# A change to a kernel

A Trainium2 kernel in raw Bass. Each change is traced through the code before it is run; then its result is given, and at the end why.

## The reference

~~~python
import numpy as np
import jax
import jax.numpy as jnp
def _softmax(x, axis=-1):
    return jax.nn.softmax(x, axis=axis)
def _gelu(x):
    return jax.nn.gelu(x, approximate=True)
def _silu(x):
    return jax.nn.silu(x)
def _sigmoid(x):
    return jax.nn.sigmoid(x)
def _layernorm(x, axis=-1, eps=1e-05):
    m = jnp.mean(x, axis=axis, keepdims=True)
    v = jnp.var(x, axis=axis, keepdims=True)
    return (x - m) / jnp.sqrt(v + eps)
def _scatter_add(tgt, idx, src, axis=0):
    return tgt.at[idx].add(src)
def _segment_sum(src, seg, n):
    return jax.ops.segment_sum(src, seg, n)
kernel_name = 'mk_adaln_d1_jaxref_r8_88c12a'
def setup_inputs(seed: int=0):
    np.random.seed(seed)
    _w = jnp.asarray
    def _L0_attn_setup():
        import math
        import jax, jax.numpy as jnp
        import numpy as np
        B, T, D = (2, 256, 256)
        NH, NKV = (32, 8)
        HD = D // NH
        key = jax.random.key(seed)
        kx, kq, kk, kv, ko = jax.random.split(key, 5)
        s = 1.0 / math.sqrt(D)
        return {'x': jax.random.normal(kx, (B, T, D), dtype=jnp.float32), 'wq': jax.random.normal(kq, (D, NH * HD), dtype=jnp.float32) * s, 'wk': jax.random.normal(kk, (D, NKV * HD), dtype=jnp.float32) * s, 'wv': jax.random.normal(kv, (D, NKV * HD), dtype=jnp.float32) * s, 'wo': jax.random.normal(ko, (NH * HD, D), dtype=jnp.float32) * s}
    _L0_attn_in = _L0_attn_setup()
    def _L0_ffn_setup():
        import jax, jax.numpy as jnp
        import numpy as np
        TOP_K = 4
        key = jax.random.key(seed)
        ks = jax.random.split(key, 8)
        B, S, D, E, H, HS = (2, 256, 256, 16, 128, 512)
        scaled = lambda k, shape, fan: jax.random.normal(k, shape, jnp.float32) * fan ** (-0.5)
        return {'x': jax.random.normal(ks[0], (B, S, D), jnp.float32), 'w_router': scaled(ks[1], (D, E), D), 'we1': scaled(ks[2], (E, D, H), D), 'we3': scaled(ks[3], (E, D, H), D), 'we2': scaled(ks[4], (E, H, D), H), 'ws1': scaled(ks[5], (D, HS), D), 'ws3': scaled(ks[6], (D, HS), D), 'ws2': scaled(ks[7], (HS, D), HS)}
    _L0_ffn_in = _L0_ffn_setup()
    _L0_c = _w((lambda *s: np.random.randn(*s).astype(np.float32) * 0.05)(2, 256))
    _L0_wmod = _w((lambda *s: np.random.randn(*s).astype(np.float32) * 0.05)(256, 6 * 256) * 256 ** (-0.5))
    _d = {'L0_attn_x': _L0_attn_in['x'], 'L0_attn_wq': _L0_attn_in['wq'], 'L0_attn_wk': _L0_attn_in['wk'], 'L0_attn_wv': _L0_attn_in['wv'], 'L0_attn_wo': _L0_attn_in['wo'], 'L0_ffn_w_router': _L0_ffn_in['w_router'], 'L0_ffn_we1': _L0_ffn_in['we1'], 'L0_ffn_we3': _L0_ffn_in['we3'], 'L0_ffn_we2': _L0_ffn_in['we2'], 'L0_ffn_ws1': _L0_ffn_in['ws1'], 'L0_ffn_ws3': _L0_ffn_in['ws3'], 'L0_ffn_ws2': _L0_ffn_in['ws2'], 'L0_c': _L0_c, 'L0_wmod': _L0_wmod}
    _x0 = _d['L0_attn_x']
    _d['L0_attn_x'] = jax.random.normal(jax.random.fold_in(jax.random.key(seed), 1), (2, 1024, 256), dtype=_x0.dtype)
    del _x0
    return _d
def reference(L0_attn_x, L0_attn_wq, L0_attn_wk, L0_attn_wv, L0_attn_wo, L0_ffn_w_router, L0_ffn_we1, L0_ffn_we3, L0_ffn_we2, L0_ffn_ws1, L0_ffn_ws3, L0_ffn_ws2, L0_c, L0_wmod):
    def _L0_attn_ref(x, wq, wk, wv, wo):
        import math
        import jax, jax.numpy as jnp
        import numpy as np
        B, T, D = (2, 256, 256)
        NH, NKV = (32, 8)
        HD = D // NH
        bsz, seqlen, _ = x.shape
        q = (x @ wq).reshape(bsz, seqlen, NH, HD).transpose(0, 2, 1, 3)
        k = (x @ wk).reshape(bsz, seqlen, NKV, HD).transpose(0, 2, 1, 3)
        v = (x @ wv).reshape(bsz, seqlen, NKV, HD).transpose(0, 2, 1, 3)
        rep = NH // NKV
        k = jnp.repeat(k, rep, axis=1)
        v = jnp.repeat(v, rep, axis=1)
        att = jnp.einsum('bhqd,bhkd->bhqk', q.astype(jnp.float32), k.astype(jnp.float32)) / math.sqrt(HD)
        mask = jnp.triu(jnp.ones((seqlen, seqlen), dtype=bool), k=1)
        att = jnp.where(mask[None, None, :, :], -jnp.inf, att)
        att = jax.nn.softmax(att, axis=-1)
        y = jnp.einsum('bhqk,bhkd->bhqd', att, v.astype(jnp.float32)).astype(q.dtype)
        y = y.transpose(0, 2, 1, 3).reshape(bsz, seqlen, NH * HD)
        return y @ wo
    def _L0_ffn_ref(x, w_router, we1, we3, we2, ws1, ws3, ws2):
        import jax, jax.numpy as jnp
        import numpy as np
        TOP_K = 4
        B, S, D = x.shape
        T = B * S
        E = w_router.shape[1]
        xt = x.reshape(T, D)
        probs = jax.nn.softmax(xt @ w_router, axis=-1)
        top_w, top_i = jax.lax.top_k(probs, TOP_K)
        top_w = top_w / jnp.sum(top_w, axis=-1, keepdims=True)
        cw = jnp.zeros((T, E), xt.dtype).at[jnp.arange(T)[:, None], top_i].add(top_w)
        g = jax.nn.silu(jnp.einsum('td,edh->teh', xt, we1)) * jnp.einsum('td,edh->teh', xt, we3)
        g = g * cw[:, :, None]
        moe_out = jnp.einsum('teh,ehd->td', g, we2)
        shared = jax.nn.silu(xt @ ws1) * (xt @ ws3) @ ws2
        k = TOP_K
        out = shared / (k + 1) + moe_out * (k / (k + 1))
        return out.reshape(B, S, D)
    x = L0_attn_x
    mod = (_silu(L0_c) @ L0_wmod).reshape(L0_c.shape[0], 6, 1, -1)
    sa, ca, ga, sb, cb, gb = (mod[:, 0], mod[:, 1], mod[:, 2], mod[:, 3], mod[:, 4], mod[:, 5])
    ga = (2 * (ga >= 0) - 1) * jnp.maximum(jnp.abs(ga), 0.25)
    gb = (2 * (gb >= 0) - 1) * jnp.maximum(jnp.abs(gb), 0.25)
    h = _layernorm(x, axis=-1) * (1 + ca) + sa
    x = x + ga * _L0_attn_ref(h, L0_attn_wq, L0_attn_wk, L0_attn_wv, L0_attn_wo)
    h = _layernorm(x, axis=-1) * (1 + cb) + sb
    x = x + gb * _L0_ffn_ref(h, L0_ffn_w_router, L0_ffn_we1, L0_ffn_we3, L0_ffn_we2, L0_ffn_ws1, L0_ffn_ws3, L0_ffn_ws2)
    return x
_drawn_inputs = setup_inputs
def setup_inputs(seed=0):
    import zlib
    import numpy as np
    out = dict(_drawn_inputs(seed))
    spreads = {}
    factors = {}
    for name, (base, spread) in spreads.items():
        noise = np.random.default_rng([zlib.crc32(name.encode()), seed]).standard_normal(out[name].shape)
        drawn = base * np.exp(spread * noise) if base else spread * noise
        out[name] = jnp.asarray(drawn.astype(out[name].dtype))
    for name, factor in factors.items():
        out[name] = (out[name] * factor).astype(out[name].dtype)
    return out
~~~

## The kernel

This version passes the check below. Parts that the changes do not touch are left out, as marked.

~~~python
from contextlib import ExitStack
import concourse.bass as bass
from concourse import mybir
F32 = mybir.dt.float32
F32R = mybir.dt.float32r
U32 = mybir.dt.uint32
ALU = mybir.AluOpType
ACT = mybir.ActivationFunctionType
AX = mybir.AxisListType
P = 128
B, T, D = 2, 1024, 256
NH, NKV, HD = 32, 8, 8
REP = NH // NKV
DC = D // P
TT = 512
TJ = TT // P
NT = B * T // P
NPASS = B * T // TT
GROUPS = B * NKV
TC = T // P
E, H, HS, TOPK = 16, 128, 512, 4
NE = E + HS // H
NEARLY = 4
NLATE = NE - NEARLY
WCOLS = DC * 2 * H + D
W13 = DC * 2 * H
EPS = 1e-5
SCALE = HD ** -0.5
LEAST = -3.0e38
MASKED = -1.0e30
PROD = 4 * HD
STACK = PROD + 2
STEPS = [(0, c, c * P) for c in range(TC // 2)] + [(1, c, max(0, c - TC // 2) * P) for c in range(TC)]
NSTEP = len(STEPS)
WIDE = [(P, (0, 2), (0, 4, 2), 0, 0, True), (2 * P, (0, 2), (2, 3, 1), 0, 2, False),
        (2 * P, (0, 2), (1, 2, 1), 0, 0, True), (4 * P, (0, 1), (4, 5, 1), 0, 1, False),
        (4 * P, (0, 1), (3, 4, 1), 0, 0, True), (4 * P, (1, 2), (4, 5, 1), 0, 1, False),
        (4 * P, (1, 2), (3, 4, 1), 0, 0, True), (P, (0, 2), (4, 8, 2), 4, 0, True),
        (2 * P, (0, 2), (6, 7, 1), 4, 2, False), (2 * P, (0, 2), (5, 6, 1), 4, 0, True),
        (4 * P, (0, 1), (7, 8, 1), 4, 0, True), (4 * P, (1, 2), (7, 8, 1), 4, 0, True)]
NARROW = [(hp, hh, i) for i in (5, 6, 7) for hh in range(2) for hp in range(2)]
NPAIR = len(WIDE)
SLOTS = 3
AHEAD = 6
NBUF = 3
LAG = 2
assert len(NARROW) == NPAIR and NSTEP == NPAIR and NSTEP % (LAG + 1) == 0
class Chain:
    def __init__(self, eng, sem, start):
        self.eng, self.sem, self.count, self.start = eng, sem, 0, start
    def link(self, ins):
        self.count += 1
        ins.then_inc(self.sem, 1)
        self.eng.wait_ge(self.sem, self.start + self.count)
def block_kernel(nc, x_in, wq_in, wk_in, wv_in, wo_in, wr_in, we1_in, we3_in, we2_in,
                 ws1_in, ws3_in, ws2_in, c_in, wmod_in, out):
    q_dram = nc.dram_tensor("q_parts", (2, GROUPS, 2 * HD, REP // 2, T), F32, kind="Internal").ap()
    k_dram = nc.dram_tensor("k_parts", (PROD, GROUPS, T), F32, kind="Internal").ap()
    m_dram = nc.dram_tensor("max_rows", (GROUPS, 2, REP * TC, 4, 32), F32, kind="Internal").ap()
    y_dram = nc.dram_tensor("y_sums", (GROUPS, P, T), F32, kind="Internal").ap()
    r_dram = nc.dram_tensor("row_reciprocals", (B, NH, T), F32, kind="Internal").ap()
# ... lines 62 to 64 left out
    with whole:
        def sb(stack, name, shape, dt):
            return stack.enter_context(nc.sbuf_tensor(name, shape, dt))
        def sem(name):
            return whole.enter_context(nc.semaphore(name))
        psum = whole.enter_context(nc.psum_tensor("psum", [P, 8, 512], F32))
        bank = [psum[:, i, :] for i in range(8)]
# ... lines 72 to 75 left out
        modc = sb(whole, "modc", [P, B, 2, DC, 2], F32)
        ident = sb(whole, "ident", [P, P], F32)
        wo_sb = sb(whole, "wo_sb", [P, DC, D], F32)
        wr_sb = sb(whole, "wr_sb", [P, DC, E], F32)
# ... lines 80 to 82 left out
        rstd = sb(whole, "rstd", [P, NT], F32)
        def settled(eng):
            eng.sem_inc(passed, 1)
        passed = sem("passed")
        def moments(dve, link, tile):
            settled(dve)
            for j in range(TJ):
                ins = dve.bn_stats(stats[:, tile + j, :], x_sb[:, tile + j, :])
            link(ins)
        def deviations(dve, link, b, sqrt_ready, sqrt_done):
            tiles = slice(b * TC, (b + 1) * TC)
            settled(dve)
            for j in range(b * TC, (b + 1) * TC):
                ins = dve.bn_aggr(mv[:, j, :], stats[:, j, :])
            link(ins)
            dve.tensor_scalar(sd[:, tiles], mv[:, tiles, 1], EPS, None, ALU.add).then_inc(sqrt_ready, 1)
            dve.wait_ge(sqrt_done, b + 1)
            link(dve.reciprocal(rstd[:, tiles], sd[:, tiles]))
        def square_roots(act, b, ready, done):
            tiles = slice(b * TC, (b + 1) * TC)
            act.wait_ge(ready, b + 1)
            act.activation(sd[:, tiles], sd[:, tiles], ACT.Sqrt).then_inc(done, 1)
        def normalise(dve, tile, xn):
            for j in range(TJ):
                ins = dve.tensor_scalar(xn[:, j, :], x_sb[:, tile + j, :], mv[:, tile + j, 0:1],
                                        rstd[:, bass.ds(tile + j, 1)], ALU.subtract, ALU.mult)
            return ins
        attn = ExitStack()
        qs = [sb(attn, f"qs{k}", [P, REP // 2, T], F32R) for k in range(NBUF)]
        ks = [sb(attn, f"ks{k}", [P, T], F32R) for k in range(NBUF)]
        ku = [sb(attn, f"ku{k}", [P, T], F32R) for k in range(NBUF)]
        v_aug = sb(attn, "v_aug", [P, GROUPS, TC, 32], F32)
        k_parts = sb(attn, "k_parts_sb", [NKV * HD, 2, 2, TT], F32)
        causal = sb(attn, "causal", [P, TT], F32)
        causal_r = sb(attn, "causal_r", [P, TT], F32R)
        ident_r = sb(attn, "ident_r", [P, P], F32R)
        l_sb = sb(attn, "l_sb", [P, T // 4], F32)
        consts2, v_ones = sem("consts2_ready"), sem("v_ones")
        stack_in = [sem(f"stacks_loaded_{k}") for k in range(NBUF)]
        LOADS = 16 * 8
        def load_stacks(eng, group):
            buf = group % NBUF
            for hp in range(2):
                for dup in range(2):
                    at = 64 * hp + 2 * HD * dup
                    eng.dma_start(qs[buf][at:at + 2 * HD].bitcast(F32), q_dram[hp, group]).then_inc(stack_in[buf], 16)
                for tile in (ku, ks):
                    eng.dma_start(tile[buf][64 * hp:64 * hp + PROD, :].bitcast(F32), k_dram[:, group, :]).then_inc(stack_in[buf], 16)
        pro = ExitStack()
        wq_sb = sb(pro, "wq_sb", [P, DC, NH * HD], F32)
        wq_turned = sb(pro, "wq_turned", [P, DC, 2, REP // 2 * HD, NKV], F32)
        wk_sb = sb(pro, "wk_sb", [P, DC, NKV * HD], F32)
        wv_sb = sb(pro, "wv_sb", [P, DC, NKV * HD], F32)
        wmod_sb = sb(pro, "wmod_sb", [P, DC, 6 * D], F32)
        c_sb = sb(pro, "c_sb", [P, DC, B], F32)
        c_rep = sb(pro, "c_rep", [P, DC, B, P], F32)
        g_rows = sb(pro, "g_rows", [P, 2, B, D], F32)
        g_sign = sb(pro, "g_sign", [P, 2, B, D], F32)
        g_size = sb(pro, "g_size", [P, 2, B, D], F32)
        xn = sb(pro, "xn", [P, 2, TJ, D], F32)
        h_t = sb(pro, "h_t", [P, 2, DC, TT], F32)
        q_parts = [w[:].rearrange("p e n -> p (e n)")[:, 0:2 * DC * TT].rearrange("p (a m t) -> p a m t", a=2, m=DC)
                   for w in (w_hi, w_lo)]
        c_in_s, wmod_s, wmod_g_s, wqkv_s, wor_s = sem("c_loaded"), sem("wmod_loaded"), sem("wmod_gates_loaded"), sem("wqkv_loaded"), sem("wo_wr_loaded")
        x_s = [sem(f"x_loaded_{k}") for k in range(2 * B)]
        wq_done = sem("wq_turned")
        gates_read, p1 = sem("gates_read"), sem("pool_chain1")
        consts_s, c_silu, c_repd = sem("consts_ready"), sem("c_silu"), sem("c_repeated")
        modc_mm, gate_mm, mod_done = sem("modc_mm"), sem("gate_mm"), sem("mod_done")
        d1 = sem("dve_chain1")
        var1, sqrt1, xn1 = sem("var1_ready"), sem("sqrt1_done"), sem("xn1_ready")
        xt_full, ht_ready = sem("xt_full"), sem("ht_ready")
        q_full, k_full, v_full = sem("q_full"), sem("k_full"), sem("v_full")
        hi_done, lo_done, v_done = sem("qk_high_done"), sem("qk_low_done"), sem("v_done")
        qk_out = [sem(f"qk_out_{k}") for k in range(2)]
        OUTS1 = 16 * (2 * DC + 4)
        zeros_s = sem("stacks_zeroed")
        MODCOLS = [1, 0, 4, 3]
        GATES = (2, 5)
        wmod_view = wmod_in.rearrange("(c p) n -> p c n", p=P)
        QKV = DC + 1
        with nc.Block() as block:
            @block.sync
            def _(sp):
                sp.dma_start(c_sb[:, :, 0], c_in[0, :].rearrange("(c p) -> p c", p=P),
                             allow_slow_non_contiguous=True).then_inc(c_in_s, 16)
                sp.dma_start(c_sb[:, :, 1], c_in[1, :].rearrange("(c p) -> p c", p=P),
                             allow_slow_non_contiguous=True).then_inc(c_in_s, 16)
                for g, which in enumerate(GATES):
                    sp.dma_start(wmod_sb[:, :, which * D:(which + 1) * D],
                                 wmod_view[:, :, which * D:(which + 1) * D]).then_inc(wmod_g_s, 16)
                for q in range(4):
# ... lines 175 to 183 left out
                for b in range(B):
                    for half in range(2):
                        n = 2 * b + half + 1
                        toks = slice(half * TT, (half + 1) * TT)
                        for m in range(DC):
                            sp.wait_ge(lo_done, QKV * n + m + 1)
                            for part in range(2):
                                rows = q_dram[m, b * NKV:(b + 1) * NKV, part * HD:(part + 1) * HD, :, toks]
                                sp.dma_start(rows.rearrange("g d h t -> (d h) g t"),
                                             q_parts[half][:, part, m, :].bitcast(F32)).then_inc(qk_out[half], 16)
                        sp.wait_ge(lo_done, QKV * n + QKV)
                        for part in range(2):
                            for dup in range(2):
                                row = (2 * part + dup) * HD
                                sp.dma_start(k_dram[row:row + HD, b * NKV:(b + 1) * NKV, toks].rearrange("d g t -> g d t"),
                                             k_parts[:, half, part, :]).then_inc(qk_out[half], 16)
                    if b == 0:
                        for half in range(2):
                            sp.wait_ge(qk_out[half], 16 + OUTS1)
                        sp.wait_ge(zeros_s, 3 * NBUF)
                        for group in range(NBUF):
                            load_stacks(sp, group)
                sp.wait_ge(wor_s, 32)
            @block.gpsimd
            def _(pool):
                pool.memset(ident[:], 0.0).then_inc(consts_s, 1)
                pool.wait_ge(consts_s, 1)
                pool.affine_select(out=ident[:, :], in_=ident[:, :], compare_op=ALU.not_equal, fill=1.0, base=0,
                                   pattern=[[-1, P]], channel_multiplier=1).then_inc(consts_s, 1)
                pool.memset(v_aug[:], 1.0).then_inc(v_ones, 1)
                for buf in range(NBUF):
                    for tile in (qs, ku, ks):
                        pool.memset(tile[buf][:].bitcast(F32), 0.0).then_inc(zeros_s, 1)
                pool.memset(causal[:], 0.0).then_inc(consts2, 1)
                pool.wait_ge(consts2, 1)
                pool.affine_select(out=causal[:, :], in_=causal[:, :], compare_op=ALU.is_ge, fill=MASKED,
                                   base=0, pattern=[[0, TT // P], [-1, P]], channel_multiplier=1).then_inc(consts2, 1)
                pool.wait_ge(consts2, 2)
                pool.tensor_copy(causal_r[:], causal[:])
                pool.wait_ge(consts_s, 2)
                pool.tensor_copy(ident_r[:], ident[:])
                chain = Chain(pool, p1, 0)
                pool.wait_ge(gates_read, 1)
                chain.link(pool.tensor_scalar(g_sign[:], g_rows[:], 0.0, 2.0, ALU.is_ge, ALU.mult))
                chain.link(pool.tensor_scalar(g_sign[:], g_sign[:], -1.0, None, ALU.add))
                chain.link(pool.tensor_tensor(out=g_size[:], in0=g_rows[:], in1=g_sign[:], op=ALU.mult))
                chain.link(pool.tensor_scalar(g_size[:], g_size[:], 0.25, None, ALU.max))
                chain.link(pool.tensor_tensor(out=gate[:], in0=g_sign[:], in1=g_size[:], op=ALU.mult))
                pool.tensor_scalar(gate[:, 1, :, :], gate[:, 1, :, :], 1.0 / (TOPK + 1), None, ALU.mult)
            @block.scalar
            def _(act):
                for half in range(2):
                    act.sem_inc(qk_out[half], 16)
                act.wait_ge(c_in_s, 32)
                act.activation(c_sb[:], c_sb[:], ACT.Silu).then_inc(c_silu, 1)
                square_roots(act, 0, var1, sqrt1)
                act.wait_ge(gate_mm, 1)
                act.activation(g_rows[:], psum[:, 6:8, :].rearrange("p g (b d) -> p g b d", b=B), ACT.Copy).then_inc(gates_read, 1)
                act.wait_ge(wqkv_s, 16 * 3)
                for kc in range(DC):
                    act.activation(wq_turned[:, kc], wq_sb[:, kc, :].rearrange("p (v x h) -> p h x v", v=NKV, h=2),
                                   ACT.Copy).then_inc(wq_done, 1)
                square_roots(act, 1, var1, sqrt1)
                with act.Fori(0, B) as b:
                    for half in range(2):
                        n = 2 * b + half + 1
                        act.wait_ge(qk_out[half], OUTS1 * b + 16)
                        for m in range(DC):
                            act.wait_ge(q_full, DC * (n - 1) + m + 1)
                            act.activation(q_parts[half][:, 0, m, :], bank[2 + m][:], ACT.Copy).then_inc(hi_done, 1)
                        act.wait_ge(k_full, n)
                        act.activation(k_parts[:, half, 0, :].bitcast(F32R), bank[4][0:NKV * HD, :], ACT.Copy).then_inc(hi_done, 1)
            @block.tensor
            def _(pe):
# ... lines 258 to 266 left out
                def transposes(n):
                    half = (n - 1) % 2
                    pe.wait_ge(xn1, n)
                    for c in range(DC):
                        for j in range(TJ):
                            last = pe.transpose(bank[6 * half + c][:, j * P:(j + 1) * P],
                                                xn[:, half, j, c * P:(c + 1) * P], ident[:])
                        last.then_inc(xt_full, 1)
                def modulation():
                    pe.wait_ge(wmod_s, 64)
                    for k, which in enumerate(MODCOLS):
                        for c in range(DC):
                            for kc in range(DC):
                                last = pe.matmul(bank[5][:, (k * DC + c) * B:(k * DC + c + 1) * B],
                                                 wmod_sb[:, kc, which * D + c * P:which * D + (c + 1) * P],
                                                 c_sb[:, kc, :], start=(kc == 0), stop=(kc == DC - 1))
                    last.then_inc(modc_mm, 1)
# ... lines 284 to 305 left out
                pe.wait_ge(gates_read, 1)
                pe.wait_ge(consts_s, 2)
                transposes(1)
                transposes(2)
# ... lines 310 to 318 left out
            def _(dve):
                dve.sem_inc(v_done, 1)
                dve.sem_inc(lo_done, QKV)
                dve.wait_ge(v_ones, 1)
                chain = Chain(dve, d1, 0)
                dve.wait_ge(c_silu, 1)
                dve.tensor_copy(c_rep[:], c_sb[:].unsqueeze(3).to_broadcast([P, DC, B, P])).then_inc(c_repd, 1)
                for q in range(2 * B):
                    dve.wait_ge(x_s[q], 16)
# ... lines 328 to 332 left out
                def shifted(n):
                    b, half = (n - 1) // 2, (n - 1) % 2
                    for c in range(DC):
                        dve.wait_ge(xt_full, DC * (n - 1) + c + 1)
                        dve.tensor_scalar(h_t[:, half, c, :], bank[6 * half + c][:], modc[:, b, 0, c, 0:1],
                                          modc[:, b, 0, c, 1:2], ALU.mult, ALU.add).then_inc(ht_ready, 1)
# ... lines 339 to 377 left out
        wide_bank, narrow_bank, sum_bank = 4, 6, 7
# ... lines 379 to 387 left out
        NDIAG = TC
        l_in = [sem(f"l_loaded_{b}") for b in range(B)]
        l_recip, r_out = sem("l_reciprocal"), [sem(f"r_out_{b}") for b in range(B)]
        def row_sums_in(eng, b, tile, loaded):
            rows = y_dram[b * NKV:(b + 1) * NKV].rearrange("g (h r) (q t) -> g h r q t", r=32, q=4)
            eng.dma_start(tile[:], rows[:, :, HD, :, :]).then_inc(loaded, 16)
        def reciprocals_out(eng, b, tile):
            eng.dma_start(r_dram[b].rearrange("n (q t) -> (n q) t", q=4), tile[:]).then_inc(r_out[b], 16)
        def load_expert(eng, raw, w1, w3, w2, loaded):
            cols = raw[:, 0:W13].rearrange("p (c w h) -> p c w h", c=DC, w=2)
            eng.dma_start(cols[:, :, 0, :], w1.rearrange("(c p) h -> p c h", p=P)).then_inc(loaded, 16)
            eng.dma_start(cols[:, :, 1, :], w3.rearrange("(c p) h -> p c h", p=P)).then_inc(loaded, 16)
            eng.dma_start(raw[:, W13:WCOLS], w2).then_inc(loaded, 16)
        with nc.Block() as block:
            @block.sync
            def _(sp):
                def rows_in(group):
# ... lines 405 to 407 left out
                    for b in range(4):
                        sp.dma_start(rows[b], neg_parts[32 * b:32 * (b + 1)].rearrange("p s x -> p s x")).then_inc(row_out, 16)
                    sp.wait_ge(row_out, 64 * (group + 1))
                    half = REP * TC // 2
                    for hp in range(2):
                        at = 64 * hp + PROD
                        sp.dma_start(qs[buf][at:at + 2].bitcast(F32).rearrange("p h t -> p (h t)"),
                                     m_dram[group, :, hp * half:(hp + 1) * half].rearrange("s x b q -> s (x b q)"))\
                          .then_inc(row_in[buf], 16)
                def sums_out(group, half):
                    sp.wait_ge(y_done, 2 * group + half + 1)
                    sp.dma_start(y_dram[group, :, half * TT:(half + 1) * TT], y_sb[:, half, :]).then_inc(y_out[half], 16)
# ... lines 420 to 445 left out
            def _(pool):
                def split_rows(group):
                    pool.wait_ge(turned, group + 1)
                    if group:
                        pool.wait_ge(row_out, 64 * group)
                    pool.tensor_copy(neg_parts[:, 0, :].bitcast(F32R), neg_max_t[:]).then_inc(split, 1)
                    pool.wait_ge(split, 2 * group + 1)
                    pool.tensor_tensor(out=neg_parts[:, 1, :].bitcast(F32R), in0=neg_max_t[:], in1=neg_parts[:, 0, :],
                                       op=ALU.subtract).then_inc(split, 1)
                split_rows(0)
                for group in range(GROUPS):
                    for s, (half, c, off) in enumerate(STEPS):
                        if c >= half * (TC // 2):
                            pool.wait_ge(p_full, 2 * NSTEP * group + 2 * s + 2)
                            tile = probs[:, s % (LAG + 1), :, off:off + P]
                            pool.affine_select(out=tile, in_=tile, compare_op=ALU.is_ge, fill=0.0, base=0,
                                               pattern=[[0, REP], [1, P]], channel_multiplier=-1).then_inc(p_masked, 1)
                        if s == 4 and group < NEARLY:
                            pool.wait_ge(hi2, group + 1)
                            pool.tensor_tensor(out=w_lo[:, group, :], in0=w_raw[:, group % 2, :],
                                               in1=w_hi[:, group, :].bitcast(F32), op=ALU.subtract).then_inc(lo2, 1)
                        if s == NSTEP - AHEAD + 1 and group + 1 < GROUPS:
                            split_rows(group + 1)
            @block.scalar
            def _(act):
                def sums(group, half):
                    act.wait_ge(pv_done, NSTEP * group + (TC // 2, NSTEP)[half])
                    if group:
                        act.wait_ge(y_out[half], 16 * group)
                    act.activation(y_sb[:, half, :], bank[sum_bank][:, :], ACT.Copy).then_inc(y_done, 1)
                for group in range(GROUPS):
                    for s, (half, c, off) in enumerate(STEPS):
                        if NSTEP * group + s > LAG:
                            act.wait_ge(pv_done, NSTEP * group + s - LAG)
                        for hh in range(2):
                            act.wait_ge(st_full, 2 * NSTEP * group + 2 * s + hh + 1)
                            act.activation(probs[:, s % (LAG + 1), 2 * hh:2 * hh + 2, off:TT],
                                           psum[:, 2 * hh:2 * hh + 2, off:TT], ACT.Exp, scale=SCALE).then_inc(p_full, 1)
                        if s == 1 and group:
                            sums(group - 1, 1)
                        if s == 5:
                            sums(group, 0)
                        if s == 3 and group < NEARLY:
                            act.wait_ge(raw_in[group % 2], 48 * (group // 2 + 1))
                            act.activation(w_hi[:, group, :], w_raw[:, group % 2, :], ACT.Copy).then_inc(hi2, 1)
                sums(GROUPS - 1, 1)
            @block.tensor
            def _(pe):
                def wide(n):
                    group = n // NPAIR
                    w, (h0, h1), tiles, chunk, _, diagonal = WIDE[n % NPAIR]
                    segments = [(hh, i) for hh in range(h0, h1) for i in range(*tiles)]
                    buf = group % NBUF
                    if n % NPAIR == 0:
                        pe.wait_ge(stack_in[buf], LOADS * (group // NBUF + 1))
                    if n:
                        pe.wait_ge(wide_free, n)
                    if diagonal:
                        for hp in range(2):
                            cols = bank[wide_bank + hp][:].rearrange("p (s w) -> p s w", w=w)[:, :, w - P:w]
                            pe.matmul(cols, ident_r[:], causal_r[:, 0:len(segments) * P].rearrange("p (s w) -> p s w", w=P),
                                      start=True, stop=False, skip_group_check=True)
                    for k, (hh, i) in enumerate(segments):
                        key = i * P if w == P else chunk * P
                        for hp in range(2):
                            rows = slice(64 * hp, 64 * hp + 64)
                            last = pe.matmul(bank[wide_bank + hp][:, k * w:(k + 1) * w], qs[buf][rows, hh, i * P:(i + 1) * P],
                                             ku[buf][rows, key:key + w], start=(k == 0 and not diagonal),
                                             stop=(k == len(segments) - 1), skip_group_check=True)
                    last.then_inc(wide_full, 1)
                def narrow(n):
                    group = n // NPAIR
                    hp, hh, i = NARROW[n % NPAIR]
                    buf, rows = group % NBUF, slice(64 * hp, 64 * hp + 64)
                    if n:
                        pe.wait_ge(narrow_free, n)
                    pe.matmul(bank[narrow_bank][:], qs[buf][rows, hh, i * P:(i + 1) * P], ku[buf][rows, 0:TT],
                              start=True, stop=True).then_inc(narrow_full, 1)
                def scores(group, s, hh):
                    half, c, off = STEPS[s]
                    buf = group % NBUF
                    if s == 0 and hh == 0:
                        pe.wait_ge(row_in[buf], 32 * (group // NBUF + 1))
                    if 2 * NSTEP * group + 2 * s + hh > 1:
                        pe.wait_ge(p_full, 2 * NSTEP * group + 2 * s + hh - 1)
                    for hp in range(2):
                        rows = slice(64 * hp, 64 * hp + 64)
                        last = pe.matmul(bank[2 * hh + hp][:, off:TT], ks[buf][rows, c * P:(c + 1) * P],
                                         qs[buf][rows, hh, half * TT + off:(half + 1) * TT],
                                         start=True, stop=True)
                    last.then_inc(st_full, 1)
                def product(group, s):
                    half, c, off = STEPS[s]
                    if c == 0 and 2 * group + half:
                        pe.wait_ge(y_done, 2 * group + half)
                    pe.wait_ge(p_full, 2 * NSTEP * group + 2 * s + 2)
                    if c >= half * (TC // 2):
                        pe.wait_ge(p_masked, NDIAG * group + c + 1)
                    for h in range(REP):
                        last = pe.matmul(bank[sum_bank][32 * h:32 * h + 32, off:TT], v_aug[:, group, c, :],
                                         probs[:, s % (LAG + 1), h, off:TT], start=(c == 0),
                                         stop=(c == (TC // 2, TC)[half] - 1), skip_group_check=True)
                    last.then_inc(pv_done, 1)
                pe.wait_ge(parts_set, 1 + 2 * NBUF)
                for n in range(NPAIR + AHEAD):
                    wide(n)
                    narrow(n)
                for group in range(GROUPS):
                    for s in range(NSTEP):
# ... lines 555 to 561 left out
                        if s >= LAG:
                            product(group, s - LAG)
                        elif group:
                            product(group - 1, s - LAG + NSTEP)
                for s in range(NSTEP - LAG, NSTEP):
                    product(GROUPS - 1, s)
            @block.vector
            def _(dve):
                def wide(n):
                    w, (h0, h1), tiles, _, slot, _ = WIDE[n % NPAIR]
                    dve.wait_ge(wide_full, n + 1)
                    dve.tensor_reduce(out=max_parts[:, :, h0:h1, slice(*tiles), slot],
                                      in_=psum[:, wide_bank:wide_bank + 2, :].rearrange("p a (s w) -> p (a s) w", w=w),
                                      axis=AX.X, op=ALU.max).then_inc(wide_free, 1)
                def narrow(n):
                    hp, hh, i = NARROW[n % NPAIR]
                    dve.wait_ge(narrow_full, n + 1)
                    dve.tensor_reduce(out=max_parts[:, hp, hh, i:i + 1, 1], in_=bank[narrow_bank][:],
                                      axis=AX.X, op=ALU.max).then_inc(narrow_free, 1)
                def negated(group):
                    dve.wait_ge(wide_free, NPAIR * (group + 1))
                    dve.wait_ge(narrow_free, NPAIR * (group + 1))
                    dve.tensor_reduce(out=neg_max[:], in_=max_parts[:].rearrange("p a h i s -> p (a h i) s"),
                                      axis=AX.X, op=ALU.max, negate=True).then_inc(neg_done, 1)
                    dve.wait_ge(neg_done, group + 1)
                    if group:
                        dve.wait_ge(split, 2 * group)
                    dve.transpose(neg_max_t[:], neg_max[:]).then_inc(turned, 1)
                dve.memset(max_parts[:], LEAST).then_inc(parts_set, 1)
                for buf in range(NBUF):
                    for hp in range(2):
                        at = 64 * hp + PROD
                        dve.memset(ks[buf][at:at + 2, :].bitcast(F32), 1.0).then_inc(parts_set, 1)
                dve.wait_ge(parts_set, 1 + 2 * NBUF)
                for n in range(NPAIR * GROUPS):
                    wide(n)
# ... lines 598 to 620 left out
        lg_bank, T_BANKS = 6, (4, 0)
        def sums_in(eng, n):
            b, toks = n // 2, slice(n % 2 * TT, (n % 2 + 1) * TT)
            for m in range(DC):
                src = y_dram[b * NKV + 4 * m:b * NKV + 4 * m + 4, :, toks].rearrange("g (h r) t -> g h r t", r=32)
                eng.dma_start(y_t[:, n, m, :], src[:, :, 0:HD, :]).then_inc(y_in[n], 16)
        def recips_in(eng, n):
            b, toks = n // 2, slice(n % 2 * TT, (n % 2 + 1) * TT)
            for m in range(DC):
                src = r_dram[b, 16 * m:16 * m + 16, toks].unsqueeze(1).to_broadcast([16, HD, TT])
                eng.dma_start(r_t[:, n, m, :], src).then_inc(y_in[n], 16)
        with nc.Block() as block:
            @block.sync
# ... lines 634 to 647 left out
            def _(pool):
                pool.wait_ge(yn_done, 1)
                for n in range(1, NPASS):
                    pool.wait_ge(y_in[n], 64)
                    pool.tensor_tensor(out=y_t[:, n], in0=y_t[:, n], in1=r_t[:, n], op=ALU.mult).then_inc(yn_done, 1)
                with pool.Fori(0, B) as b:
                    for half in range(2):
                        toks = bass.ds(b * T + half * TT, TT)
                        pool.wait_ge(h2_hi_s, DC * (2 * b + half + 1))
                        pool.tensor_tensor(out=h2_lo[:, :, toks], in0=h2[:, half], in1=h2_hi[:, :, toks].bitcast(F32),
                                           op=ALU.subtract).then_inc(h2_lo_s, 1)
# ... lines 659 to 674 left out
                def output(n):
                    pe.wait_ge(yn_done, n)
                    if n > 2:
                        pe.wait_ge(resid, n - 2)
                    for j in range(TJ):
                        for m in range(DC):
                            last = pe.matmul(bank[2 * ((n - 1) % 2) + j // 2][:, (j % 2) * D:(j % 2 + 1) * D],
                                             y_t[:, n - 1, m, j * P:(j + 1) * P],
                                             wo_gated[:, (n - 1) // 2, m, :], start=(m == 0), stop=(m == DC - 1))
                    last.then_inc(att_full, 1)
                def transposes(n):
                    half = (n - 1) % 2
                    pe.wait_ge(xn2_done, n)
                    if n > 2:
                        pe.wait_ge(h2_hi_s, DC * (n - 2))
                    elif n == 2:
                        pe.wait_ge(resid, 3)
                    for c in range(DC):
                        for j in range(TJ):
                            last = pe.transpose(bank[T_BANKS[half] + c][:, j * P:(j + 1) * P],
                                                xn2[:, half, j, c * P:(c + 1) * P], ident[:])
                        last.then_inc(xt2_full, 1)
                def router(n):
                    half = (n - 1) % 2
                    pe.wait_ge(h2_done, DC * n)
                    for j in range(TJ):
                        tile = (n - 1) * TJ + j
                        for c in range(DC):
                            last = pe.matmul(bank[lg_bank][:, tile * E:(tile + 1) * E],
                                             h2[:, half, c, j * P:(j + 1) * P], wr_sb[:, c, :],
                                             start=(c == 0), stop=(c == DC - 1))
                    last.then_inc(lg_full, 1)
# ... lines 707 to 719 left out
                def residual(n):
                    half, tiles = (n - 1) % 2, slice((n - 1) * TJ, n * TJ)
                    dve.wait_ge(att_full, n)
                    dve.tensor_tensor(out=x_sb[:, tiles, :], in0=x_sb[:, tiles, :],
                                      in1=psum[:, 2 * half:2 * half + 2, :].rearrange("p a (c d) -> p (a c) d", c=2),
                                      op=ALU.add).then_inc(resid, 1)
                    dve.wait_ge(resid, n)
                    moments(dve, link, (n - 1) * TJ)
                def normal(n):
                    normalise(dve, (n - 1) * TJ, xn2[:, (n - 1) % 2]).then_inc(xn2_done, 1)
# ... lines 730 to 770 left out
        POOLJ = 1
        NACC = E + 1
        def weights(e):
            return (w_hi[:, e, :], w_lo[:, e, :]) if e < NEARLY else (wl_hi[:, e - NEARLY, :], wl_lo[:, e - NEARLY, :])
        with nc.Block() as block:
# ... lines 776 to 792 left out
            def _(pool):
                pool.iota(iota16[:], pattern=[[1, E]], base=0, channel_multiplier=0,
                          allow_small_or_imprecise_dtypes=True).then_inc(iota_s, 1)
                for k in range(NLATE):
                    pool.wait_ge(wl_in[k % 2], 48 * (k // 2 + 1))
# ... lines 798 to 801 left out
                with pool.Fori(0, B) as b, pool.Fori(0, 2) as half:
# ... lines 803 to 805 left out
                    pool.tensor_tensor(out=fin[:, 0:POOLJ], in0=fin[:, 0:POOLJ],
                                       in1=gate[:, 1, bass.ds(b, 1), :].to_broadcast([P, POOLJ, D]), op=ALU.mult).then_inc(gated[0], 1)
                    pool.wait_ge(gated[0], t + 1)
                    pool.tensor_tensor(out=x_sb[:, tiles, :], in0=x_sb[:, tiles, :], in1=fin[:, 0:POOLJ], op=ALU.add)\
                        .then_inc(fin_done[0], 1)
            @block.scalar
            def _(act):
                act.wait_ge(lg_ready, 1)
                act.activation(lg[:], lg[:], ACT.Exp).then_inc(lg_exp, 1)
                with act.Fori(0, NPASS) as t:
                    def high(e):
                        act.wait_ge(mult_done, NE * t + e + 1 + 2)
                        act.wait_ge(down_done, NE * t + e - 1 + 2)
                        act.activation(g_hi[:, e % 2, :], mid[:, e % 2, :], ACT.Copy).then_inc(ghi_done, 1)
                    for e in range(NE):
                        act.wait_ge(up_full, NE * t + e + 1)
# ... lines 822 to 866 left out
            def _(dve):
# ... lines 868 to 897 left out
                with dve.Fori(0, B) as b, dve.Fori(0, 2) as half:
                    t = 2 * b + half
                    def low(e):
                        dve.wait_ge(ghi_done, NE * t + e + 1)
                        dve.tensor_tensor(out=g_lo[:, e % 2, :], in0=mid[:, e % 2, :], in1=g_hi[:, e % 2, :].bitcast(F32),
                                          op=ALU.subtract).then_inc(glo_done, 1)
# ... lines 904 to 933 left out
                    dve.tensor_tensor(out=fin[:, POOLJ:TJ], in0=fin[:, POOLJ:TJ],
                                      in1=gate[:, 1, bass.ds(b, 1), :].to_broadcast([P, TJ - POOLJ, D]), op=ALU.mult).then_inc(gated[1], 1)
                    dve.wait_ge(gated[1], t + 1)
                    dve.tensor_tensor(out=x_sb[:, tiles, :], in0=x_sb[:, tiles, :], in1=fin[:, POOLJ:TJ], op=ALU.add)\
                       .then_inc(fin_done[1], 1)
        moe.close()
_INS = ["L0_attn_x", "L0_attn_wq", "L0_attn_wk", "L0_attn_wv", "L0_attn_wo", "L0_ffn_w_router", "L0_ffn_we1",
        "L0_ffn_we3", "L0_ffn_we2", "L0_ffn_ws1", "L0_ffn_ws3", "L0_ffn_ws2", "L0_c", "L0_wmod"]
def kernel(**inputs):
# ... lines 943 to 948 left out
    for name in _INS:
# ... lines 950 to 954 left out
        args.append(nc.dram_tensor(f"in_{name}_dram", a.shape, _mybir.dt.from_np(a.dtype), kind="ExternalInput").ap())
    args.append(nc.dram_tensor("out_0_dram", (B, T, D), _mybir.dt.float32, kind="ExternalOutput").ap())
# ... lines 957 to 960 left out
~~~

## The check

Each version is built for the chip and then run in the instruction-level simulator with its race detector on. The run must end, and the outputs must be finite and agree with the reference within bounds. A version can fail by a data race, a semaphore race, a deadlock, NaN or inf, wrong values, a read of memory that it has not written, or a refusal by the build. The simulator fills memory that was never written with NaN and refuses most reads of bytes that still belong to an earlier tile.

## Change 1, to the kernel above

~~~diff
--- before.py
+++ after.py
@@ -27,9 +27,10 @@
 EPS = 1e-5
 SCALE = HD ** -0.5
 LEAST = -3.0e38
-MASKED = -1.0e30
 PROD = 4 * HD
 STACK = PROD + 2
+SPAN, BEFORE, STEP, LATER = 4, 50, 33, 27
+assert SPAN * (P // 2 - PROD) == P
 STEPS = [(0, c, c * P) for c in range(TC // 2)] + [(1, c, max(0, c - TC // 2) * P) for c in range(TC)]
 NSTEP = len(STEPS)
 WIDE = [(P, (0, 2), (0, 4, 2), 0, 0, True), (2 * P, (0, 2), (2, 3, 1), 0, 2, False),
@@ -111,23 +112,32 @@
         qs = [sb(attn, f"qs{k}", [P, REP // 2, T], F32R) for k in range(NBUF)]
         ks = [sb(attn, f"ks{k}", [P, T], F32R) for k in range(NBUF)]
         ku = [sb(attn, f"ku{k}", [P, T], F32R) for k in range(NBUF)]
+        kx = [sb(attn, f"kx{k}", [P, T], F32R) for k in range(NBUF)]
+        ky = [sb(attn, f"ky{k}", [P, T], F32R) for k in range(NBUF)]
         v_aug = sb(attn, "v_aug", [P, GROUPS, TC, 32], F32)
         k_parts = sb(attn, "k_parts_sb", [NKV * HD, 2, 2, TT], F32)
-        causal = sb(attn, "causal", [P, TT], F32)
-        causal_r = sb(attn, "causal_r", [P, TT], F32R)
-        ident_r = sb(attn, "ident_r", [P, P], F32R)
+        before = sb(attn, "before", [P, P], F32)
+        marks = sb(attn, "marks", [P, P], F32)
         l_sb = sb(attn, "l_sb", [P, T // 4], F32)
-        consts2, v_ones = sem("consts2_ready"), sem("v_ones")
+        consts2, v_ones = sem("diagonal_ready"), sem("v_ones")
         stack_in = [sem(f"stacks_loaded_{k}") for k in range(NBUF)]
-        LOADS = 16 * 8
+        LOADS = 16 * 16
         def load_stacks(eng, group):
             buf = group % NBUF
             for hp in range(2):
                 for dup in range(2):
                     at = 64 * hp + 2 * HD * dup
                     eng.dma_start(qs[buf][at:at + 2 * HD].bitcast(F32), q_dram[hp, group]).then_inc(stack_in[buf], 16)
-                for tile in (ku, ks):
-                    eng.dma_start(tile[buf][64 * hp:64 * hp + PROD, :].bitcast(F32), k_dram[:, group, :]).then_inc(stack_in[buf], 16)
+                at = 64 * hp + PROD
+                eng.dma_start(qs[buf][at:at + 2].bitcast(F32).rearrange("p h (n k) -> p (h n) k", k=P),
+                              before[at:at + 2, :].unsqueeze(1).to_broadcast([2, REP // 2 * TC, P])).then_inc(stack_in[buf], 16)
+                rows = slice(64 * hp, 64 * hp + PROD)
+                for tile in (ks, ku, ky):
+                    eng.dma_start(tile[buf][rows, :].bitcast(F32), k_dram[:, group, :]).then_inc(stack_in[buf], 16)
+                halves = k_dram[:, group, :].rearrange("r (a k) -> r a k", a=2)
+                places = kx[buf][rows].bitcast(F32).rearrange("p (a k) -> p a k", a=2)
+                eng.dma_start(places[:, :, 0:3 * P], halves[:, :, 0:3 * P]).then_inc(stack_in[buf], 16)
+                eng.dma_start(places[:, :, 3 * P:], halves[:, :, 0:P]).then_inc(stack_in[buf], 16)
         pro = ExitStack()
         wq_sb = sb(pro, "wq_sb", [P, DC, NH * HD], F32)
         wq_turned = sb(pro, "wq_turned", [P, DC, 2, REP // 2 * HD, NKV], F32)
@@ -156,7 +166,7 @@
         hi_done, lo_done, v_done = sem("qk_high_done"), sem("qk_low_done"), sem("v_done")
         qk_out = [sem(f"qk_out_{k}") for k in range(2)]
         OUTS1 = 16 * (2 * DC + 4)
-        zeros_s = sem("stacks_zeroed")
+        zeros_s, marked, q_marked = sem("k_stacks_zeroed"), sem("k_stacks_marked"), sem("q_stacks_marked")
         MODCOLS = [1, 0, 4, 3]
         GATES = (2, 5)
         wmod_view = wmod_in.rearrange("(c p) n -> p c n", p=P)
@@ -200,7 +210,9 @@
                     if b == 0:
                         for half in range(2):
                             sp.wait_ge(qk_out[half], 16 + OUTS1)
-                        sp.wait_ge(zeros_s, 3 * NBUF)
+                        sp.wait_ge(zeros_s, 4 * NBUF)
+                        sp.wait_ge(marked, 2 * NBUF)
+                        sp.wait_ge(q_marked, NBUF)
                         for group in range(NBUF):
                             load_stacks(sp, group)
                 sp.wait_ge(wor_s, 32)
@@ -210,18 +222,30 @@
                 pool.wait_ge(consts_s, 1)
                 pool.affine_select(out=ident[:, :], in_=ident[:, :], compare_op=ALU.not_equal, fill=1.0, base=0,
                                    pattern=[[-1, P]], channel_multiplier=1).then_inc(consts_s, 1)
+                chain = Chain(pool, consts2, 0)
+                chain.link(pool.memset(before[:], 0.0))
+                chain.link(pool.memset(marks[:], 0.0))
+                for hp in range(2):
+                    rows, base = slice(64 * hp, 64 * hp + 64), -SPAN * PROD
+                    chain.link(pool.affine_select(out=before[rows], in_=before[rows], compare_op=ALU.is_ge, fill=2.0 ** BEFORE,
+                                                  base=-base, pattern=[[1, P]], channel_multiplier=-SPAN))
+                    for a in range(SPAN - 1):
+                        chain.link(pool.affine_select(out=before[rows], in_=before[rows], compare_op=ALU.not_equal,
+                                                      fill=2.0 ** (BEFORE - STEP * (a + 1)), base=base + a,
+                                                      pattern=[[-1, P]], channel_multiplier=SPAN))
+                    for a in range(SPAN):
+                        chain.link(pool.affine_select(out=marks[rows], in_=marks[rows], compare_op=ALU.not_equal,
+                                                      fill=-2.0 ** (LATER - BEFORE + STEP * a), base=base + a,
+                                                      pattern=[[-1, P]], channel_multiplier=SPAN))
+                for buf in range(NBUF):
+                    for tile in (ks, ku, kx, ky):
+                        pool.memset(tile[buf][:].bitcast(F32), 0.0).then_inc(zeros_s, 1)
+                pool.wait_ge(zeros_s, 4 * NBUF)
+                for buf in range(NBUF):
+                    for tile, n0, n1 in ((kx, 1, 4), (ky, 3, 4)):
+                        blocks = tile[buf][:].rearrange("p (a n k) -> p a n k", a=2, k=P)[:, :, n0:n1, :]
+                        pool.tensor_copy(blocks, marks[:].unsqueeze(1).unsqueeze(1).to_broadcast([P, 2, n1 - n0, P]))                            .then_inc(marked, 1)
                 pool.memset(v_aug[:], 1.0).then_inc(v_ones, 1)
-                for buf in range(NBUF):
-                    for tile in (qs, ku, ks):
-                        pool.memset(tile[buf][:].bitcast(F32), 0.0).then_inc(zeros_s, 1)
-                pool.memset(causal[:], 0.0).then_inc(consts2, 1)
-                pool.wait_ge(consts2, 1)
-                pool.affine_select(out=causal[:, :], in_=causal[:, :], compare_op=ALU.is_ge, fill=MASKED,
-                                   base=0, pattern=[[0, TT // P], [-1, P]], channel_multiplier=1).then_inc(consts2, 1)
-                pool.wait_ge(consts2, 2)
-                pool.tensor_copy(causal_r[:], causal[:])
-                pool.wait_ge(consts_s, 2)
-                pool.tensor_copy(ident_r[:], ident[:])
                 chain = Chain(pool, p1, 0)
                 pool.wait_ge(gates_read, 1)
                 chain.link(pool.tensor_scalar(g_sign[:], g_rows[:], 0.0, 2.0, ALU.is_ge, ALU.mult))
@@ -236,6 +260,10 @@
                     act.sem_inc(qk_out[half], 16)
                 act.wait_ge(c_in_s, 32)
                 act.activation(c_sb[:], c_sb[:], ACT.Silu).then_inc(c_silu, 1)
+                act.wait_ge(consts2, 2 + 4 * SPAN)
+                for buf in range(NBUF):
+                    act.activation(qs[buf][:].rearrange("p h (n k) -> p (h n) k", k=P),
+                                   before[:].unsqueeze(1).to_broadcast([P, REP // 2 * TC, P]), ACT.Copy).then_inc(q_marked, 1)
                 square_roots(act, 0, var1, sqrt1)
                 act.wait_ge(gate_mm, 1)
                 act.activation(g_rows[:], psum[:, 6:8, :].rearrange("p g (b d) -> p g b d", b=B), ACT.Copy).then_inc(gates_read, 1)
@@ -500,18 +528,18 @@
                         pe.wait_ge(stack_in[buf], LOADS * (group // NBUF + 1))
                     if n:
                         pe.wait_ge(wide_free, n)
-                    if diagonal:
-                        for hp in range(2):
-                            cols = bank[wide_bank + hp][:].rearrange("p (s w) -> p s w", w=w)[:, :, w - P:w]
-                            pe.matmul(cols, ident_r[:], causal_r[:, 0:len(segments) * P].rearrange("p (s w) -> p s w", w=P),
-                                      start=True, stop=False, skip_group_check=True)
                     for k, (hh, i) in enumerate(segments):
                         key = i * P if w == P else chunk * P
                         for hp in range(2):
                             rows = slice(64 * hp, 64 * hp + 64)
+                            if not diagonal:
+                                keys = ku[buf][rows, key:key + w]
+                            elif i % 4 == 0:
+                                keys = kx[buf][rows, (i + 3) * P:(i + 4) * P]
+                            else:
+                                keys = (kx, kx, ky)[i % 4 - 1][buf][rows, key:key + w]
                             last = pe.matmul(bank[wide_bank + hp][:, k * w:(k + 1) * w], qs[buf][rows, hh, i * P:(i + 1) * P],
-                                             ku[buf][rows, key:key + w], start=(k == 0 and not diagonal),
-                                             stop=(k == len(segments) - 1), skip_group_check=True)
+                                             keys, start=(k == 0), stop=(k == len(segments) - 1), skip_group_check=True)
                     last.then_inc(wide_full, 1)
                 def narrow(n):
                     group = n // NPAIR
~~~

### Trace

1. Inventory in diff order.
 - Constants: `MASKED` goes; `SPAN, BEFORE, STEP, LATER = 4, 50, 33, 27` arrive.
 - Buffers: `kx`, `ky` (three each), `before`, `marks` arrive; `causal`, `causal_r`, `ident_r` go; `LOADS = 16 * 16`.
 - `load_stacks`: a `before` DMA into two `qs` rows, keys into `ks`, `ku`, `ky`, and two DMAs into `kx`.
 - SP: waits on `zeros_s`, `marked`, `q_marked`.
 - Pool: builds both tables, zeroes four stack sets, copies marks; its old mask block and two `consts2` waits, one `consts_s` wait go.
 - ACT: waits `consts2`, writes `qs`.
 - PE `wide`: the identity matmul goes; diagonal segments read `kx` or `ky`.

2. The assert: 4 * (64 - 32) = 128 = P, and `P`, `PROD` are defined above it. Each 64-row half has product rows 0..31, leaving rows 32..63 for 32 groups of four keys.

3. Is the table arithmetic a causal mask? With local row p and r = p - 32, `before` keeps 0 where 128 - 4p + q >= 0, else takes 2^50. So q < 4r gets 2^50; rows p < 32 stay zero. Then q = 4r + a gets 2^(50-33(a+1)): 2^17, 2^-16, 2^-49 for a = 0, 1, 2, and zero for a = 3. `marks` at key 4r + a holds -2^(-23+33a): -2^-23, -2^10, -2^43, -2^76. Each key has one nonzero row. A query before the block gives -2^27, -2^60, -2^93 or -2^126, all finite. Inside the block with query offset a', the product is -2^(27+33(a-a'-1)): -2^27 or beyond for a > a', -2^-6 at a = a', less for earlier keys. Queries after the block give 0.

4. Does the -2^-6 on the diagonal spoil results? The product enters only `wide`, whose maximum is the subtracted row constant. A constant wrong by at most 1/64 cancels between numerator and `v_aug`'s ones column. Real masking of `probs` remains Pool's `affine_select` with fill 0.0. No value error. Powers of two also survive F32R.

5. Does the affine index restart on `rows` beginning at partition 64? The Trainium skill does not say. If it did not, the upper half would have no nonzero marks: row base 128 upward never equals q < 128. The upper half would then have an unmasked maximum, generally still an upper bound on the allowed scores. Either reading keeps finite scores, though the second could shrink terms.

6. Key placement. `places[:, :, 0:3 * P]` copies blocks 0, 1, 2 of each half; `places[:, :, 3 * P:]` receives block 0 again. Marks lie on `kx` blocks 1, 2, 3 and `ky` block 3 of each half. Trips of `wide`: first, i = 0 reads `kx` block 3, which has block 0's keys and marks; i = 2, w = P reads `kx` block 2. i = 1 reads blocks 0..1 with only 1 marked. i = 3 reads `ky` 0..3 with 3 marked. Later i = 4 reads `kx` block 7 (keys of 4), i = 6 block 6, i = 5 blocks 4..5, and last, i = 7, `ky` 4..7. Every diagonal width matches its bank slice.

7. PSUM flags without the identity matmul: `start=(k == 0)` goes once to each of banks 4 and 5. By the Trainium skill's PSUM page that clears the bank's bits and overwrites; k = 1..3 find clear bits in disjoint columns and overwrite. Each half keeps its own bank, so two row tiles do not write one bank. The following `wide` still waits `wide_free`.

8. Do unmasked uses see the huge `qs` rows? `ku` is memset to zero and loaded only in rows 0..31, so 2^50 meets 0. `narrow` reads `ku` as well. In `scores`, `ks` rows 34..63 are zero, rows 32..33 are 1.0, and `qs` rows 32..33 then hold the maximum parts. Finite times zero is zero.

9. Are `qs` rows 32..33 restored and not raced? Row parts are written only after `negated`, which waits all 12 `wide_free` and 12 `narrow_free` of the group, so their old reads have ended. For a reused buffer `load_stacks` writes `before` back and `wide` waits `stack_in`. Count: per hp 2 + 1 + 3 + 2 = 8 DMAs, 16 in all, 256 increments = `LOADS`. The guard before a later `load_stacks` is not printed. The old loads already overwrote `qs` and `ks` rows that the same `scores` matmuls read, and `kx`, `ky` are last read by the earlier `wide` on the in-order PE.

10. Pool semaphores. Chain: 2 memsets + 2 * (1 + 3 + 4) = 18; ACT waits 2 + 16 = 18. `zeros_s` collects 4 * 3 = 12 and is waited at 12 before the copies, so memset and copy on `kx`, `ky` are ordered. `marked` collects 6, `q_marked` 3; SP waits exactly those. SP's read of `before` follows from `q_marked`, since ACT waited for the chain. `ks` and `ku` zeroes are in the 12.

11. Removed waits: `consts2` 1 and 2 guarded `causal`; `consts_s` 2 guarded `ident_r`. PE keeps `pe.wait_ge(consts_s, 2)` for `ident`. Could the late `v_ones` deadlock DVE? Pool before it waits only on its own increments, and ACT's new wait depends only on Pool, so there is no cycle.

12. Operands. `qs` as `p (h n) k` is [P, 16, 128], matching the broadcast; h and n merge since T = 8 * 128. The mark copy is [128, 2, 3, 128] or [128, 2, 1, 128], partition plus three dims. Pool touches SBUF only. The `before` DMA has 2 partitions, and a source may repeat.

13. Space. Added: 6 * 4096 + 1024 bytes; removed 4608: +20992. Printed shapes in the prologue: `attn` about 98 KiB and `pro` about 47 KiB. The `whole` list is partly left out; its recoverable shapes (x, two weight sets, gate, wo) come to about 46 KiB. That is about 191 KiB of roughly 208, with small tiles unseen.

14. Weighing: the riskiest new access is the rewrite of `qs` rows 32..33 with `before`, closed by the 256-count `stack_in` wait before `wide` and by the `wide_free` and `narrow_free` waits before the row parts. Residual doubt: space and the unprinted reload guard. The forecast is a pass.

Verdict before the run: it passes the check (chance of passing: 80 in 100).

### Result

The version passed the check.

## Why change 1 passed

A near version produced NaN or inf:

~~~text
NonfiniteError: psum has 24200 nonfinite elements, 18.463134765625%
~~~

From that version to this one (the hunks that bear on the fault; 6 others are left out):

~~~diff
--- before.py
+++ after.py
@@ -30,6 +30,6 @@
 PROD = 4 * HD
 STACK = PROD + 2
-SPAN, BEFORE, STEP = 5, 120, 40
-MARKED = -(-P // SPAN)
+SPAN, BEFORE, STEP, LATER = 4, 50, 33, 27
+assert SPAN * (P // 2 - PROD) == P
 STEPS = [(0, c, c * P) for c in range(TC // 2)] + [(1, c, max(0, c - TC // 2) * P) for c in range(TC)]
 NSTEP = len(STEPS)
@@ -221,10 +223,9 @@
                 pool.affine_select(out=ident[:, :], in_=ident[:, :], compare_op=ALU.not_equal, fill=1.0, base=0,
                                    pattern=[[-1, P]], channel_multiplier=1).then_inc(consts_s, 1)
-                pool.memset(no_max[:], 0.0).then_inc(zeros_s, 1)
                 chain = Chain(pool, consts2, 0)
                 chain.link(pool.memset(before[:], 0.0))
                 chain.link(pool.memset(marks[:], 0.0))
                 for hp in range(2):
-                    rows, base = slice(64 * hp, 64 * hp + 64), -SPAN * STACK
+                    rows, base = slice(64 * hp, 64 * hp + 64), -SPAN * PROD
                     chain.link(pool.affine_select(out=before[rows], in_=before[rows], compare_op=ALU.is_ge, fill=2.0 ** BEFORE,
                                                   base=-base, pattern=[[1, P]], channel_multiplier=-SPAN))
@@ -235,15 +236,14 @@
                     for a in range(SPAN):
                         chain.link(pool.affine_select(out=marks[rows], in_=marks[rows], compare_op=ALU.not_equal,
-                                                      fill=-2.0 ** (STEP * a + 32 - BEFORE), base=base + a,
+                                                      fill=-2.0 ** (LATER - BEFORE + STEP * a), base=base + a,
                                                       pattern=[[-1, P]], channel_multiplier=SPAN))
                 for buf in range(NBUF):
-                    for tile in (ks, kx, ky):
+                    for tile in (ks, ku, kx, ky):
                         pool.memset(tile[buf][:].bitcast(F32), 0.0).then_inc(zeros_s, 1)
-                pool.wait_ge(zeros_s, 1 + 3 * NBUF)
+                pool.wait_ge(zeros_s, 4 * NBUF)
                 for buf in range(NBUF):
-                    for tile, n0, n1 in ((kx, 1, 3), (ky, 3, 4)):
+                    for tile, n0, n1 in ((kx, 1, 4), (ky, 3, 4)):
                         blocks = tile[buf][:].rearrange("p (a n k) -> p a n k", a=2, k=P)[:, :, n0:n1, :]
                         pool.tensor_copy(blocks, marks[:].unsqueeze(1).unsqueeze(1).to_broadcast([P, 2, n1 - n0, P]))                            .then_inc(marked, 1)
-                    pool.tensor_copy(kz[buf][:], marks[:].unsqueeze(1).to_broadcast([P, 2, P])).then_inc(marked, 1)
                 pool.memset(v_aug[:], 1.0).then_inc(v_ones, 1)
                 chain = Chain(pool, p1, 0)
~~~

The weakest place is the largest mask product. Every marked key has one nonzero row in each 64-row half of `marks`, so a masked score carries one product of `before` and `marks`, and it must stay below fp32's limit, just under 2^128. With `SPAN, BEFORE, STEP, LATER = 4, 50, 33, 27` the smallest and largest marks are -2^-23 and -2^76. The largest product is therefore -2^(50+76) = -2^126, which is finite.

The near version had `SPAN, BEFORE, STEP = 5, 120, 40` and `fill=-2.0 ** (STEP * a + 32 - BEFORE)`. Its marks for a = 3 and a = 4 are -2^32 and -2^72, and against 2^120 they give -2^152 and -2^192. Inside a block, the first query's 2^80 against -2^72 also gives -2^152.

Per 128 by 128 diagonal block, group r (0 to 24) loses 5r + (5r + 1) elements, which sums to 3025. The first `wide` fills banks 4 and 5 with eight such blocks: 8 * 3025 = 24200 of 131072, or 18.463134765625%. The message's figures match exactly.

`SPAN` of 4 needs 32 rows, which `base = -SPAN * PROD` supplies. The rule is fp32 range, worked from the code and confirmed by the message's count. A chip was not run.

The trace in hindsight. The forecast was right. Step 3 decided it, since it multiplied the tables out and found -2^126, "all finite".

One detail there is false: "-2^-6 at a = a'" fails for a' = 3, where `range(SPAN - 1)` leaves `before` zero, so the product is 0. Step 4's bound of 1/64 still holds.

Step 5 left open whether the pattern restarts at partition 64. The near run's 24200 needs 3025 in each of eight blocks, four of them from the upper half, so it restarts in the simulator.

Step 13's total and step 9's reload guard rested partly on left-out lines. The pass settles both for the simulator: the build fitted and no race was reported.

To carry over. When a mask is built as a matmul of powers of two, multiply the largest entry of one table by the largest entry of the other that it can meet, and check that the exponent stays below 128, not just that each table is finite.
